# A change to a kernel

A Trainium2 kernel in raw Bass for eight cores. Each change is traced through the code before it is run; then its result is given, and at the end why.

## The inputs

From the reference program:

~~~python
kernel_name = 'mk_prb_d1_jaxref_1024_f3efc2'
def setup_inputs(seed: int = 0):
    np.random.seed(seed)
    _w = jnp.asarray
    def _L0_attn_setup():
        import jax, jax.numpy as jnp
        import numpy as np
        NUM_HEADS = 16
        DIM = 1024
        HARMONICS = 32
        B, L = (2, 2048)
        def holo_linear(x, basis, phase, amp):
            resonance = jnp.einsum('bli,hi->blh', x, basis)
            w = amp * jnp.cos(phase)
            return jnp.einsum('blh,oh->blo', resonance, w)
        key = jax.random.key(seed)
        ks = jax.random.split(key, 13)
        two_pi = 2.0 * np.pi
        def make_proj(k0, k1):
            basis = jax.random.normal(k0, (HARMONICS, DIM), dtype=jnp.float32)
            basis = basis / jnp.linalg.norm(basis, axis=1, keepdims=True)
            phase = jax.random.normal(k1, (DIM, HARMONICS), dtype=jnp.float32) * two_pi
            amp = jnp.ones((DIM, HARMONICS), dtype=jnp.float32) / HARMONICS
            return (basis, phase, amp)
        x = jax.random.normal(ks[0], (B, L, DIM), dtype=jnp.float32)
        bq, pq, aq = make_proj(ks[1], ks[2])
        bk, pk, ak = make_proj(ks[3], ks[4])
        bv, pv, av = make_proj(ks[5], ks[6])
        bo, po, ao = make_proj(ks[7], ks[8])
        return {'x': x, 'basis_q': bq, 'phase_q': pq, 'amp_q': aq, 'basis_k': bk, 'phase_k': pk, 'amp_k': ak, 'basis_v': bv, 'phase_v': pv, 'amp_v': av, 'basis_o': bo, 'phase_o': po, 'amp_o': ao}
    _L0_attn_in = _L0_attn_setup()
    def _L0_ffn_setup():
        import jax, jax.numpy as jnp
        import numpy as np
        B, S, D = (1, 2048, 1024)
        E, K, F = (8, 2, 1408)
        NS = 2
        SCALE = 2.5
        def _swiglu_mlp(x, wg, wu, wd):
            return jax.nn.silu(x @ wg) * (x @ wu) @ wd
        key = jax.random.key(seed)
        ks = jax.random.split(key, 8)
        s = 0.02
        return {'hidden_states': jax.random.normal(ks[0], (B, S, D), jnp.float32), 'gate_w': jax.random.normal(ks[1], (E, D), jnp.float32) * s, 'w_gate': jax.random.normal(ks[2], (E, D, F), jnp.float32) * s, 'w_up': jax.random.normal(ks[3], (E, D, F), jnp.float32) * s, 'w_down': jax.random.normal(ks[4], (E, F, D), jnp.float32) * s, 'sw_gate': jax.random.normal(ks[5], (D, F * NS), jnp.float32) * s, 'sw_up': jax.random.normal(ks[6], (D, F * NS), jnp.float32) * s, 'sw_down': jax.random.normal(ks[7], (F * NS, D), jnp.float32) * s}
    _L0_ffn_in = _L0_ffn_setup()
    _d = {
        "L0_attn_x": _L0_attn_in["x"],
        "L0_attn_basis_q": _L0_attn_in["basis_q"],
        "L0_attn_phase_q": _L0_attn_in["phase_q"],
        "L0_attn_amp_q": _L0_attn_in["amp_q"],
        "L0_attn_basis_k": _L0_attn_in["basis_k"],
        "L0_attn_phase_k": _L0_attn_in["phase_k"],
        "L0_attn_amp_k": _L0_attn_in["amp_k"],
        "L0_attn_basis_v": _L0_attn_in["basis_v"],
        "L0_attn_phase_v": _L0_attn_in["phase_v"],
        "L0_attn_amp_v": _L0_attn_in["amp_v"],
        "L0_attn_basis_o": _L0_attn_in["basis_o"],
        "L0_attn_phase_o": _L0_attn_in["phase_o"],
        "L0_attn_amp_o": _L0_attn_in["amp_o"],
        "L0_ffn_gate_w": _L0_ffn_in["gate_w"],
        "L0_ffn_w_gate": _L0_ffn_in["w_gate"],
        "L0_ffn_w_up": _L0_ffn_in["w_up"],
        "L0_ffn_w_down": _L0_ffn_in["w_down"],
        "L0_ffn_sw_gate": _L0_ffn_in["sw_gate"],
        "L0_ffn_sw_up": _L0_ffn_in["sw_up"],
        "L0_ffn_sw_down": _L0_ffn_in["sw_down"],
    }
    _x0 = _d["L0_attn_x"]
    _d["L0_attn_x"] = jax.random.normal(jax.random.fold_in(jax.random.key(seed), 1), (8, 2048, 1024), dtype=_x0.dtype)
    del _x0
    return _d
~~~

## The kernel

This version passes the check below. Parts that the changes do not touch are left out, as marked.

~~~python
import numpy as np
from contextlib import ExitStack
import concourse.bass as bass
import concourse.mybir as mybir
from concourse.bass_utils import run_bass_kernel_spmd
F32 = mybir.dt.float32
BF16 = mybir.dt.bfloat16
I32 = mybir.dt.int32
AF = mybir.ActivationFunctionType
ALU = mybir.AluOpType
AX = mybir.AxisListType.X
T = 2048
D = 1024
NC8 = 8
NT = 16
NTG = 4
NHEAD = 16
HARM = 32
E = 8
NFM = 11
NMOE = E * NFM
NFS = 22
NHID = NMOE + NFS
GSZ = 4
BIG = 100.0
EPS_LN = 1e-5
TWO_PI = 6.283185307179586
HALF_PI = 1.5707963267948966
INV_2PI = 1.0 / TWO_PI
PI_LO = 3.1415925
FBLK = ((0, 512), (512, 512), (1024, 384))
MT = NT
WPIECES = ((0, 1), (2, 3), (4,), (5,))
NG = NHEAD // 4
STEPS = [(qb, g, kc, pr) for qb in range(NTG) for g in range(NG)
         for kc in range(NT) for pr in range(2)]
NSTEP = len(STEPS)
NUNIT = NFS * NTG
FILL0, FILL1 = 30, 500
WDA = 8
def blocks_done(s):
    return max(0, min(4 * NUNIT, (s + 1 - FILL0) * 4 * NUNIT // (FILL1 - FILL0)))
def units_at(s, part):
    return [q // 4 for q in range(blocks_done(s - 1), blocks_done(s)) if q % 4 == part]
C_BQ, C_BK, C_BV, C_BO, C_GW, C_PH, C_AM, NPAR = 0, 256, 512, 768, 1024, 1088, 2112, 3136
SEM_NAMES = (
# ... lines 47 to 52 left out
    "t_st", "a_exp", "t_pv", "v_pv", "v_rn", "t_ro", "a_ro",
    "dws0", "dws1", "dwd", "t_xg", "a_th", "v_h", "t_xu", "v_gl",
    "dxa", "dxb", "t_dn", "v_o", "doa", "dob",
    "t_g", "t_u", "t_gt", "t_x0", "t_x1", "t_y", "a_si", "a_x0", "a_x1", "a_y",
    "v_g", "v_gt", "v_y", "d_g0", "g_scd", "dwe0", "dwe1",
) + tuple(f"d_g1_{e}" for e in range(8)) + tuple(f"d_sc_{e}" for e in range(8))
def build_nc():
    nc = bass.Bass("TRN2", target_bir_lowering=False)
    x_h = nc.dram_tensor("x", [T, D], F32, kind="ExternalInput")
    par_h = nc.dram_tensor("par", [128, NPAR], F32, kind="ExternalInput")
    w_gate_h = nc.dram_tensor("w_gate", [E, D, 1408], F32, kind="ExternalInput")
    w_up_h = nc.dram_tensor("w_up", [E, D, 1408], F32, kind="ExternalInput")
    w_down_h = nc.dram_tensor("w_down", [E, 1408, D], F32, kind="ExternalInput")
    sw_gate_h = nc.dram_tensor("sw_gate", [D, 2816], F32, kind="ExternalInput")
    sw_up_h = nc.dram_tensor("sw_up", [D, 2816], F32, kind="ExternalInput")
    sw_down_h = nc.dram_tensor("sw_down", [2816, D], F32, kind="ExternalInput")
    out_h = nc.dram_tensor("out", [T, D], F32, kind="ExternalOutput")
    xn_d = nc.dram_tensor("xn_d", [T, D], BF16, kind="Internal")
    list_d = nc.dram_tensor("list_d", [128 * 128, 2], F32, kind="Internal")
    def sb(name, shape, dtype, stack, side=None):
        if side is None:
            return stack.enter_context(nc.sbuf_tensor(name, shape, dtype))
        return stack.enter_context(nc.sbuf_tensor(name, shape, dtype, side=side))
    def pt(name, shape, dtype, stack):
        return stack.enter_context(nc.psum_tensor(name, shape, dtype))
# ... lines 78 to 87 left out
    list_sb = sb("list_sb", [128, 256], F32, so)
    tok_idx = sb("tok_idx", [128, 128], I32, so)
    ntile = sb("ntile", [128, 8], I32, so)
    w_bd = sb("w_bd", [128, D], BF16, so)
    reso4 = sb("reso4", [128, T], BF16, so)
    st1 = ExitStack()
    sb("scratch_gap", [128, 2 * T], BF16, st1)
    w_bf = sb("w_bf", [128, 4 * 256], BF16, st1)
    w_am = sb("w_am", [32, 512], BF16, st1)
    basq = sb("basq", [128, NC8 * HARM], BF16, st1)
# ... lines 98 to 150 left out
    g_all = sb("g_all", [128, NFS * T], BF16, st_g)
# ... lines 152 to 170 left out
    hg = [sb(f"hg{b}", [128, 512], F32, st_a) for b in range(2)]
# ... lines 172 to 174 left out
    p_f = [pt(f"p_f{b}", [128, 512], F32, st2p) for b in range(2)]
# ... lines 176 to 184 left out
    st4.close()
    st_g.close()
    st5 = ExitStack()
    xg0 = sb("xg0", [128, D], BF16, st5)
    xg1 = [sb(f"xg1_{b}", [128, D], BF16, st5) for b in range(2)]
    xgT0 = [sb(f"xgT0_{b}", [128, D], BF16, st5) for b in range(2)]
    xgT1 = [sb(f"xgT1_{b}", [128, D], BF16, st5) for b in range(2)]
    silu = [sb(f"silu{b}", [128, 512], BF16, st5) for b in range(2)]
    g_tm = [sb(f"g_tm{b}", [128, 1408], BF16, st5) for b in range(2)]
    gT = [sb(f"gT{b}", [128, 1408], BF16, st5) for b in range(2)]
    y_sb = [sb(f"y_sb{b}", [128, D], F32, st5) for b in range(2)]
    weg, weu, wed = [], [], []
    for b in range(2):
        side = "right" if b == 0 else None
        weg.append(sb(f"weg{b}", [128, NC8 * 1408], BF16, st5, side=side))
        weu.append(sb(f"weu{b}", [128, NC8 * 1408], BF16, st5, side=side))
        wed.append(sb(f"wed{b}", [128, NFM * D], BF16, st5))
    st5p = ExitStack()
    p_g = [pt(f"p_g{b}", [128, 512], F32, st5p) for b in range(2)]
    p_u = [pt(f"p_u{b}", [128, 512], F32, st5p) for b in range(2)]
    p_y = [pt(f"p_y{b}", [128, 512], F32, st5p) for b in range(2)]
    p_gt = pt("p_gt", [128, 1024], BF16, st5p)
    p_xt = pt("p_xt", [128, 1024], BF16, st5p)
    st5p.close()
    st5.close()
    so.close()
    def v3(th):
        return th.ap().rearrange("p (i e) -> p i e", e=8)
    def b3(th16):
        return bass.AP(th16, 0, [[16, 128], [1, 16], [0, 8]])
    def fm(th, c, tg):
        return th[:, c * T + tg * 512: c * T + tg * 512 + 512]
    def expert_tiles(eng, count, tile, rest):
        def go(t):
            tile(t)
            if t + 1 < MT:
                with eng.If_cmp(count, t + 1, "IS_GT"):
                    go(t + 1)
                with eng.Else():
                    rest(t + 1)
            else:
                rest(MT)
        go(0)
    def tile_counts(eng):
        regs = [eng.alloc_register(f"nt{e}_{eng.engine.name}") for e in range(E)]
        for e in range(E):
            eng.reg_load(regs[e], ntile[0:1, e:e + 1])
        return regs
    def slot_col(th, e, t, w=1):
        return th[:, (e * MT + t) * w:(e * MT + t + 1) * w]
    def weight_piece(e, j):
        b = e % 2
        if j < 4:
            dst, src = (weg[b], w_gate_h) if j < 2 else (weu[b], w_up_h)
            c0 = (j % 2) * 4
            return (dst.ap()[:, c0 * 1408:(c0 + 4) * 1408].rearrange("p (c f) -> p c f", c=4),
                    src[e, c0 * 128:(c0 + 4) * 128, :].rearrange("(c p) f -> p c f", p=128))
        f0, f1 = (0, 6) if j == 4 else (6, NFM)
        return (wed[b].ap()[:, f0 * D:f1 * D].rearrange("p (c f) -> p c f", c=f1 - f0),
                w_down_h[e, f0 * 128:f1 * 128, :].rearrange("(c p) f -> p c f", p=128))
    def wd_chunk(f):
        return (wd_a, f * D) if f < WDA else (wd_b, (f - WDA) * D)
    def tensor_program(te, S):
# ... lines 248 to 334 left out
        def scores(s):
            qb, g, kc, pr = STEPS[s]
            if s >= 2:
                te.wait_ge(S["a_exp"], s - 1)
            for j in range(2):
                r0 = 32 * (2 * pr + j)
                mm = te.matmul(p_s[pr][:, j * 512:(j + 1) * 512],
                               resk4[r0:r0 + 32, kc * 128:(kc + 1) * 128],
                               qp[r0:r0 + 32, g * T + qb * 512:g * T + qb * 512 + 512],
                               start=True, stop=True)
            mm.then_inc(S["t_st"], 1)
# ... lines 346 to 361 left out
        def gate_up_block(q):
# ... lines 363 to 370 left out
            elif part == 2 and m >= 1:
                te.wait_ge(S["v_gl"], m)
            ws = ws_g if part < 2 else ws_u
            for c in range(4 * (part % 2), 4 * (part % 2) + 4):
# ... lines 375 to 397 left out
        for tg in range(NTG):
# ... lines 399 to 407 left out
            mm.then_inc(S["t_ro"], 1)
        te.wait_ge(S["dwd"], 16)
        for i in range(NT):
            if i >= 2:
                te.wait_ge(S["v_o"], i - 1)
            for f in range(NFS):
                if i == 0 and f == WDA:
                    te.wait_ge(S["dwd"], 48)
                wd, off = wd_chunk(f)
                for half in range(2):
                    te.matmul(p_o[i % 2][:, half * 512:half * 512 + 512],
                              g_all[:, f * T + i * 128:f * T + i * 128 + 128],
                              wd[:, off + half * 512:off + half * 512 + 512],
                              start=(f == 0), stop=False)
            if i % 4 == 0:
                te.wait_ge(S["a_ro"], i // 4 + 1)
            for half in range(2):
                mm = te.matmul(p_o[i % 2][:, half * 512:half * 512 + 512],
                               reso4[:, i * 128:(i + 1) * 128],
                               w_bd[:, half * 512:half * 512 + 512], start=False, stop=True)
            mm.then_inc(S["t_dn"], 1)
        counts = tile_counts(te)
        te.wait_ge(S["v_o"], NT)
        def x_transposes(bank, src, done):
            for c in range(NC8):
                mm = te.transpose(bank[:, c * 128:(c + 1) * 128], src[:, c * 128:(c + 1) * 128],
                                  ident_bf[:])
            mm.then_inc(done, 1)
        te.wait_ge(S["d_g0"], 16)
        x_transposes(p_gt, xg0, S["t_x0"])
        for e in range(E):
            b = e % 2
            k0 = e * MT
            def tile(t):
                k = k0 + t
                if t == 0:
                    te.wait_ge(S["dwe0"] if b == 0 else S["dwe1"], 96 * (e // 2 + 1))
                    te.wait_ge(S["a_x0"], e + 1)
                    xT = xgT0[b]
                else:
                    te.wait_ge(S["a_x1"], 15 * e + t)
                    xT = xgT1[t % 2]
                def gate_up(blk):
                    n = 3 * k + blk
                    f0, fn = FBLK[blk]
                    if n >= 2:
                        te.wait_ge(S["a_si"], max(n - 1, 3 * k0))
                    for c in range(NC8):
                        mm = te.matmul(p_g[n % 2][:, 0:fn], xT[:, c * 128:(c + 1) * 128],
                                       weg[b][:, c * 1408 + f0:c * 1408 + f0 + fn],
                                       start=(c == 0), stop=(c == NC8 - 1))
                    mm.then_inc(S["t_g"], 1)
                    if n >= 2:
                        te.wait_ge(S["v_g"], max(n - 1, 3 * k0))
                    for c in range(NC8):
                        mm = te.matmul(p_u[n % 2][:, 0:fn], xT[:, c * 128:(c + 1) * 128],
                                       weu[b][:, c * 1408 + f0:c * 1408 + f0 + fn],
                                       start=(c == 0), stop=(c == NC8 - 1))
                    mm.then_inc(S["t_u"], 1)
                def g_transposes(blk, bank):
                    te.wait_ge(S["v_g"], 3 * k + blk + 1)
                    f0, fn = FBLK[blk]
                    for q in range(fn // 128):
                        mm = te.transpose(bank[:, q * 128:(q + 1) * 128],
                                          g_tm[k % 2][:, f0 + q * 128:f0 + (q + 1) * 128],
                                          ident_bf[:])
                    mm.then_inc(S["t_gt"], 1)
                def down(lo, hi):
                    for f in range(lo, hi):
                        for half in range(2):
                            mm = te.matmul(p_y[half][:, :], gT[k % 2][:, f * 128:(f + 1) * 128],
                                           wed[b][:, f * D + half * 512:f * D + half * 512 + 512],
                                           start=(f == 0), stop=(f == NFM - 1))
                            if f == NFM - 1:
                                mm.then_inc(S["t_y"], 1)
                gate_up(0)
                gate_up(1)
                if k >= 1:
                    te.wait_ge(S["v_gt"], 3 * k)
                if t >= 1:
                    te.wait_ge(S["a_x0"], min(e + 2, E))
                g_transposes(0, p_gt)
                gate_up(2)
                if k >= 1:
                    te.wait_ge(S["a_x1"], 15 * e + t)
                g_transposes(1, p_xt)
                te.wait_ge(S["v_gt"], 3 * k + 1)
                if k >= 1:
                    te.wait_ge(S["a_y"], k)
                    te.wait_ge(S["v_y"], k)
                down(0, 4)
                g_transposes(2, p_gt)
                te.wait_ge(S["v_gt"], 3 * k + 2)
                down(4, 8)
                if t + 1 < MT:
                    te.wait_ge(S[f"d_g1_{e}"], 16 * (t + 1))
                    x_transposes(p_xt, xg1[(t + 1) % 2], S["t_x1"])
                te.wait_ge(S["v_gt"], 3 * k + 3)
                if t == 0 and e + 1 < E:
                    te.wait_ge(S["d_g0"], 16 * (e + 2))
                    x_transposes(p_gt, xg0, S["t_x0"])
                down(8, NFM)
            def rest(n):
                te.wait_ge(S["t_y"], 2 * (k0 + n))
                if n < MT:
                    te.sem_inc(S["t_g"], 3 * (MT - n))
                    te.sem_inc(S["t_u"], 3 * (MT - n))
                    te.sem_inc(S["t_gt"], 3 * (MT - n))
                    te.sem_inc(S["t_y"], 2 * (MT - n))
                if n < MT - 1:
                    te.sem_inc(S["t_x1"], MT - 1 - n)
            expert_tiles(te, counts[e], tile, rest)
    def vector_program(v, S):
        own = 0
        def chain(inst):
            nonlocal own
            own += 1
            inst.then_inc(S["v_self"], 1)
# ... lines 526 to 532 left out
        def stats(i):
            b = i % 2
            v.wait_ge(S[f"dx{i % 4}"], 16 * (i // 4 + 1))
            chain(v.bn_stats(bst[b][:, 0:6], x_tm[i % 4][:, 0:512]))
            chain(v.bn_stats(bst[b][:, 6:12], x_tm[i % 4][:, 512:1024]))
            v.wait_ge(S["v_self"], own)
            v.bn_aggr(mv[b][:], bst[b][:]).then_inc(S["v_bn"], 1)
        def rstd_nbias(i):
            b = i % 2
            v.wait_ge(S["a_sd"], i + 1)
            if i >= 2:
                v.wait_ge(S["a_xn"], i - 1)
            chain(v.reciprocal(rstd[b][:], std[b][:]))
            v.wait_ge(S["v_self"], own)
            v.tensor_scalar(nbias[b][:], mv[b][:, 0:1], rstd[b][:], -1.0, ALU.mult,
                            ALU.mult).then_inc(S["v_nb"], 1)
        v.wait_ge(S["d_par"], 16)
        P = par[:, C_PH:C_PH + 1024]
# ... lines 551 to 567 left out
        v.tensor_scalar(cw_t[:], cw_t[:], PI_LO, -PI_LO, ALU.min,
                        ALU.max).then_inc(S["v_cwred"], 1)
        def col(c0, n):
            return par[:, c0:c0 + NC8 * n].rearrange("p (c h) -> p c h", c=NC8)
# ... lines 572 to 575 left out
        for dst, c0 in ((bask4, C_BK), (baso4, C_BO)):
# ... lines 577 to 582 left out
        v.tensor_copy(rhs_v[:, :, 8:16],
                      gwd.ap().rearrange("p (c h) -> p c h", c=NC8)).then_inc(S["v_params"], 1)
        v.wait_ge(S["a_sin"], 1)
        v.tensor_tensor(w_bf[:], cw_f[:], par[:, C_AM:C_AM + 1024],
                        ALU.mult).then_inc(S["v_w"], 1)
        stats(0)
        rstd_nbias(0)
# ... lines 590 to 597 left out
        def logits_out(i):
            v.wait_ge(S["t_g8"], i + 1)
            v.tensor_reduce(lg_all[:, i * 8:(i + 1) * 8],
                            bass.AP(p_g8[i % 2], 0, [[512, 128], [1, 8], [8, 2]]), AX, ALU.add)
            v.tensor_copy(resv[:, i * HARM:(i + 1) * HARM],
                          p_g8[i % 2][:, 16:48]).then_inc(S["v_lg"], 1)
        def project_out(tg):
            v.wait_ge(S["t_k"], tg + 1)
            v.tensor_copy(resk4[:, tg * 512:(tg + 1) * 512], p_q[0][:, :]).then_inc(S["v_k"], 1)
            for g in (0, 2):
                v.wait_ge(S["t_qp"], 4 * tg + g + 1)
                v.tensor_copy(qp[:, g * T + tg * 512:g * T + tg * 512 + 512],
                              p_q[0][:, :]).then_inc(S["v_qp"], 1)
            v.wait_ge(S["v_k"], tg + 1)
            chain(v.tensor_reduce(colmax[:, 4 + tg:5 + tg], resk4[:, tg * 512:(tg + 1) * 512], AX,
                                  ALU.max, apply_absolute_value=True))
        def q_max(tg):
            v.wait_ge(S["a_qp"], 2 * (tg + 1))
            v.wait_ge(S["v_qp"], 2 * (tg + 1))
            chain(v.tensor_reduce(
                colmax[:, tg:tg + 1],
                bass.AP(qp, tg * 512, [[NG * T, 128], [T, NG], [1, 512]]),
                mybir.AxisListType.XY, ALU.max, apply_absolute_value=True))
# ... lines 621 to 647 left out
        v.tensor_reduce(cm2[:], colmax.ap().rearrange("p (k t) -> p k t", k=2), AX,
                        ALU.max).then_inc(S["v_cm"], 1)
        v.wait_ge(S["t_cm"], 1)
        chain(v.tensor_reduce(mrow[:, 0:2], p_g8[0][0:1, 0:256].rearrange("p (k t) -> p k t", k=2),
                              AX, ALU.max))
        v.wait_ge(S["v_self"], own)
        v.tensor_tensor(mval[:], mrow[:, 0:1], mrow[:, 1:2], ALU.mult).then_inc(S["v_mval"], 1)
        v.wait_ge(S["t_bb"], 1)
        v.tensor_single_scalar(bias128[:], p_g8[0][:, 256:257], -4.0,
                               ALU.mult).then_inc(S["v_bias"], 1)
        v.wait_ge(S["v_lg"], NT)
        chain(v.tensor_reduce(m16[:], v3(lg_all), AX, ALU.max))
# ... lines 660 to 717 left out
        v.tensor_tensor(slot_ent.ap().rearrange("p (i e w) -> p i e w", e=8, w=2)[:, :, :, 1],
                        v3(comb_all), b3(rw16), ALU.mult).then_inc(S["v_comb"], 1)
        v.wait_ge(S["t_rk"], 2)
        chain(v.tensor_copy(rank[:], p_f[0][:, 0:128]))
# ... lines 722 to 731 left out
        chain(v.tensor_tensor(rank[:], rank[:], spos[:], ALU.subtract))
        v.tensor_single_scalar(ntile[:], nrow_i[:], 1, ALU.max).then_inc(S["v_nt"], 1)
        v.wait_ge(S["v_self"], own)
        chain(v.tensor_tensor(rank[:], rank[:], msk[:], ALU.mult))
# ... lines 736 to 750 left out
        def swish(m):
            b = m % 2
            v.wait_ge(S["a_th"], m + 1)
            if m >= 2:
                v.wait_ge(S["v_gl"], m - 1)
            v.scalar_tensor_tensor(hg[b][:], th[b][:], 1.0, p_f[0][:, :], ALU.add,
                                   ALU.mult).then_inc(S["v_h"], 1)
        def swiglu(m):
            b, f, tg = m % 2, m // NTG, m % NTG
            v.wait_ge(S["t_xu"], m + 1)
            v.wait_ge(S["v_h"], m + 1)
            v.scalar_tensor_tensor(g_all[:, f * T + tg * 512:f * T + tg * 512 + 512], hg[b][:],
                                   0.5, p_f[1][:, :], ALU.mult,
                                   ALU.mult).then_inc(S["v_gl"], 1)
        def take_pair(n, pr):
            r0 = 64 * pr
            v.wait_ge(S["t_pv"], 32 * n + 31 + pr)
            if n >= 1:
                v.wait_ge(S["v_rn"], n)
            v.tensor_copy(r_sb[r0:r0 + 64, :], p_pv[pr][r0:r0 + 64, :]).then_inc(S["v_pv"], 1)
            v.tensor_copy(z_sb[r0:r0 + 64, :],
                          p_pv[pr][64 - r0:128 - r0, :]).then_inc(S["v_pv"], 1)
        def invert(n, part):
            v.wait_ge(S["v_pv"], 4 * n + 4)
            if n >= 1:
                v.wait_ge(S["v_rn"], n)
            chain(v.reciprocal(rz[:, part * 128:part * 128 + 128],
                               z_sb[:, part * 128:part * 128 + 128]))
        def normalise(n):
            qb, g = n // NG, n % NG
            v.wait_ge(S["v_self"], own)
            v.wait_ge(S["t_pv"], 32 * n + 32)
            v.tensor_tensor(qp[:, g * T + qb * 512:g * T + qb * 512 + 512], r_sb[:], rz[:],
                            ALU.mult).then_inc(S["v_rn"], 1)
        v.wait_ge(S["dxn0"], 128)
        v.wait_ge(S["dxn1"], 128)
# ... lines 787 to 803 left out
        for i in range(NT):
            b = i % 2
            v.wait_ge(S["dxa"] if b == 0 else S["dxb"], 16 * (i // 2 + 1))
            if i >= 2:
                v.wait_ge(S["doa"] if b == 0 else S["dob"], 16 * (i // 2))
            v.wait_ge(S["t_dn"], i + 1)
            v.tensor_tensor(o4[b][:], x4[b][:], p_o[b][:, :], ALU.add).then_inc(S["v_o"], 1)
        counts = tile_counts(v)
        for e in range(E):
            k0 = e * MT
            def tile(t):
                k = k0 + t
                def glu(blk):
                    n = 3 * k + blk
                    f0, fn = FBLK[blk]
                    v.wait_ge(S["t_u"], n + 1)
                    v.wait_ge(S["a_si"], n + 1)
                    if blk == 0 and k >= 2:
                        v.wait_ge(S["t_gt"], max(3 * (k - 1), 3 * k0))
                    v.scalar_tensor_tensor(g_tm[k % 2][:, f0:f0 + fn], silu[n % 2][:, 0:fn],
                                           list_sb[:, 2 * k + 1:2 * k + 2],
                                           p_u[n % 2][:, 0:fn],
                                           ALU.mult, ALU.mult).then_inc(S["v_g"], 1)
                def g_copy(blk, bank):
                    f0, fn = FBLK[blk]
                    v.wait_ge(S["t_gt"], 3 * k + blk + 1)
                    if blk == 0 and k >= 2:
                        v.wait_ge(S["t_y"], max(2 * (k - 1), 2 * k0))
                    v.tensor_copy(gT[k % 2][:, f0:f0 + fn], bank[:, 0:fn]).then_inc(S["v_gt"], 1)
                glu(0)
                glu(1)
                g_copy(0, p_gt)
                glu(2)
                g_copy(1, p_xt)
                g_copy(2, p_gt)
                v.wait_ge(S["t_y"], 2 * k + 2)
                if t >= 2:
                    v.wait_ge(S[f"d_sc_{e}"], 16 * (t - 1))
                elif e >= 1:
                    v.wait_ge(S["g_scd"], e)
                v.tensor_copy(y_sb[k % 2][:, 512:1024], p_y[1][:, :]).then_inc(S["v_y"], 1)
            def rest(n):
                v.wait_ge(S["v_y"], k0 + n)
                if n < MT:
                    v.sem_inc(S["v_g"], 3 * (MT - n))
                    v.sem_inc(S["v_gt"], 3 * (MT - n))
                    v.sem_inc(S["v_y"], MT - n)
            expert_tiles(v, counts[e], tile, rest)
    def scalar_program(s, S):
        s.dma_start(par[:, :], par_h[:, :]).then_inc(S["d_par"], 16)
        s.wait_ge(S["v_cwred"], 1)
        s.activation(cw_f[:], cw_t[:], AF.Sin, scale=-1.0).then_inc(S["a_sin"], 1)
        def evict(i):
            b = i % 2
            s.wait_ge(S["t_th"], i + 1)
            s.activation(xnh_fm.ap().rearrange("p (c t) -> p c t", c=NC8)
                         [:, :, i * 128:(i + 1) * 128],
                         p_th[b].ap().rearrange("p (c t) -> p c t", c=NC8),
                         AF.Copy).then_inc(S["a_fm"], 1)
            s.wait_ge(S["t_tl"], i + 1)
            if i >= 2:
                s.wait_ge(S["t_g8"], i - 1)
            s.activation(xnl_t[b][:], p_tl[b][:, :], AF.Copy).then_inc(S["a_xl"], 1)
        def project_out(tg):
            s.wait_ge(S["t_rq"], tg + 1)
            if tg >= 2:
                s.wait_ge(S["t_qp"], 4 * (tg - 1))
            s.activation(resq[tg % 2][:], p_q[1][0:HARM, :], AF.Copy).then_inc(S["a_rq"], 1)
            for g in (1, 3):
                s.wait_ge(S["t_qp"], 4 * tg + g + 1)
                s.activation(qp[:, g * T + tg * 512:g * T + tg * 512 + 512], p_q[1][:, :],
                             AF.Copy).then_inc(S["a_qp"], 1)
        def std_dev(i):
            s.wait_ge(S["v_bn"], i + 1)
            if i >= 2:
                s.wait_ge(S["v_nb"], i - 1)
            s.activation(std[i % 2][:], mv[i % 2][:, 1:2], AF.Sqrt,
                         bias=epsln[:]).then_inc(S["a_sd"], 1)
# ... lines 882 to 913 left out
        for tg in range(NTG):
# ... lines 915 to 917 left out
        s.wait_ge(S["v_nt"], 1)
        counts = tile_counts(s)
        s.wait_ge(S["v_o"], NT)
        s.wait_ge(S["t_x0"], 1)
        s.activation(xgT0[0][:], p_gt[:, :], AF.Copy).then_inc(S["a_x0"], 1)
        for e in range(E):
            k0 = e * MT
            def tile(t):
                k = k0 + t
                for blk, (f0, fn) in enumerate(FBLK):
                    n = 3 * k + blk
                    s.wait_ge(S["t_g"], n + 1)
                    if n >= 2:
                        s.wait_ge(S["v_g"], max(n - 1, 3 * k0))
                    s.activation(silu[n % 2][:, 0:fn], p_g[n % 2][:, 0:fn],
                                 AF.Silu).then_inc(S["a_si"], 1)
                if t + 1 < MT:
                    s.wait_ge(S["t_x1"], 15 * e + t + 1)
                    if k >= 1:
                        s.wait_ge(S["t_u"], 3 * k)
                    s.activation(xgT1[(t + 1) % 2][:], p_xt[:, :], AF.Copy).then_inc(S["a_x1"], 1)
                if t == 0 and e + 1 < E:
                    s.wait_ge(S["t_x0"], e + 2)
                    s.activation(xgT0[(e + 1) % 2][:], p_gt[:, :], AF.Copy).then_inc(S["a_x0"], 1)
                s.wait_ge(S["t_y"], 2 * k + 1)
                if t >= 2:
                    s.wait_ge(S[f"d_sc_{e}"], 16 * (t - 1))
                elif e >= 1:
                    s.wait_ge(S["g_scd"], e)
                s.activation(y_sb[k % 2][:, 0:512], p_y[0][:, :], AF.Copy).then_inc(S["a_y"], 1)
            def rest(n):
                s.wait_ge(S["a_y"], k0 + n)
                if n < MT:
                    s.sem_inc(S["a_si"], 3 * (MT - n))
                    s.sem_inc(S["a_y"], MT - n)
                if n < MT - 1:
                    s.sem_inc(S["a_x1"], MT - 1 - n)
            expert_tiles(s, counts[e], tile, rest)
    def gpsimd_program(g, S):
        g.iota(iota2d[:, :], [[1, 128]], channel_multiplier=-1,
               allow_small_or_imprecise_dtypes=True).then_inc(S["g_iota"], 1)
# ... lines 959 to 964 left out
        def load_pair(p):
            b = p % 2
            for ws, src in ((ws_g[b], sw_gate_h), (ws_u[b], sw_up_h)):
                g.dma_start(ws.ap().rearrange("p (c f) -> p c f", c=NC8),
                            src[:, p * 256:(p + 1) * 256].rearrange("(c p) f -> p c f", p=128)
                            ).then_inc(S[f"dws{b}"], 16)
        def load_down(dst, f0, f1):
            g.dma_start(dst.rearrange("p (c f) -> p c f", c=f1 - f0),
                        sw_down_h[f0 * 128:f1 * 128, :].rearrange("(c p) f -> p c f", p=128)
                        ).then_inc(S["dwd"], 16)
        def scatter_slots(j0, j1):
            for j in range(j0, j1):
                g.indirect_dma_start(list_d[:, :],
                                     bass.IndirectOffsetOnAxis(ap=slot_addr[:, j:j + 1], axis=0),
                                     slot_ent[:, 2 * j:2 * j + 2], None).then_inc(S["d_ls"], 16)
        load_pair(0)
        load_pair(1)
# ... lines 982 to 984 left out
        scatter_slots(0, 32)
        for p in range(2, NFS // 2):
            g.wait_ge(S["t_xu"], 8 * (p - 1))
            load_pair(p)
            if p < 5:
                scatter_slots(32 * (p - 1), 32 * p)
        g.wait_ge(S["t_xu"], NUNIT)
        load_down(wd_b[:, 0:7 * D], WDA, WDA + 7)
        load_down(wd_b[:, 7 * D:14 * D], WDA + 7, NFS)
        g.wait_ge(S["v_rn"], NTG * NG)
        g.wait_ge(S["t_ro"], NTG)
        for j in range(4):
            dst, src = weight_piece(0, j)
            g.dma_start(dst, src).then_inc(S["dwe0"], 16)
        g.wait_ge(S["t_dn"], NT)
        g.wait_ge(S["v_idx"], 1)
        g.wait_ge(S["dxn0"], 128)
        g.wait_ge(S["dxn1"], 128)
        g.indirect_dma_start(xg0[:, :], None, xn_d[:, :],
                             bass.IndirectOffsetOnAxis(ap=slot_col(tok_idx, 0, 0), axis=0)
                             ).then_inc(S["d_g0"], 16)
        for j in (4, 5):
            dst, src = weight_piece(0, j)
            g.dma_start(dst, src).then_inc(S["dwe0"], 16)
        counts = tile_counts(g)
        g.wait_ge(S["v_o"], NT)
        g.wait_ge(S["doa"], 128)
        g.wait_ge(S["dob"], 128)
        for e in range(E):
            k0 = e * MT
            landed = S["dwe1"] if e % 2 == 0 else S["dwe0"]
            def load_next(t):
                if e + 1 < E:
                    for j in WPIECES[t]:
                        dst, src = weight_piece(e + 1, j)
                        g.dma_start(dst, src).then_inc(landed, 16)
            def tile(t):
                k = k0 + t
                if t + 1 < MT:
                    if k >= 1:
                        g.wait_ge(S["t_x1"], 15 * e + max(t - 1, 0))
                    g.indirect_dma_start(
                        xg1[(t + 1) % 2][:, :], None, xn_d[:, :],
                        bass.IndirectOffsetOnAxis(ap=slot_col(tok_idx, e, t + 1), axis=0)
                    ).then_inc(S[f"d_g1_{e}"], 16)
                if t == 0 and e + 1 < E:
                    g.wait_ge(S["t_x0"], e + 1)
                    g.indirect_dma_start(
                        xg0[:, :], None, xn_d[:, :],
                        bass.IndirectOffsetOnAxis(ap=slot_col(tok_idx, e + 1, 0), axis=0)
                    ).then_inc(S["d_g0"], 16)
                if t == 0 and e >= 1:
                    g.wait_ge(S["t_y"], 2 * k0)
                if t < len(WPIECES):
                    load_next(t)
                g.wait_ge(S["a_y"], k + 1)
                g.wait_ge(S["v_y"], k + 1)
                if t >= 1:
                    g.wait_ge(S[f"d_sc_{e}"], 16 * t)
                g.indirect_dma_start(
                    out_h[:, :], bass.IndirectOffsetOnAxis(ap=slot_col(tok_idx, e, t), axis=0),
                    y_sb[k % 2][:, :], None, compute_op=ALU.add).then_inc(S[f"d_sc_{e}"], 16)
            def rest(n):
                for t in range(n, len(WPIECES)):
                    load_next(t)
                g.wait_ge(S[f"d_sc_{e}"], 16 * n)
                g.sem_inc(S["g_scd"], 1)
            expert_tiles(g, counts[e], tile, rest)
    def sync_program(sy, S):
        for i in range(4):
            sy.dma_start(x_tm[i][:, :], x_h[i * 128:(i + 1) * 128, :]).then_inc(S[f"dx{i}"], 16)
        for i in range(NT):
            sy.wait_ge(S["v_xnh"], i + 1)
            sy.dma_start(xn_d[i * 128:(i + 1) * 128, :], xnh_tm[i % 2][:, :]
                         ).then_inc(S[f"dxn{i % 2}"], 16)
            if i + 4 < NT:
                sy.wait_ge(S["a_xn"], i + 1)
                sy.dma_start(x_tm[i % 4][:, :], x_h[(i + 4) * 128:(i + 5) * 128, :]
                             ).then_inc(S[f"dx{i % 4}"], 16)
        sy.wait_ge(S["d_ls"], 128 * 16)
        sy.dma_start(list_sb[:, :], list_d.ap().rearrange("(p r) w -> p (r w)", p=128)
                     ).then_inc(S["d_list"], 16)
        sy.wait_ge(S["t_xu"], NUNIT)
        for i in range(2):
            sy.dma_start(x4[i][:, :], x_h[i * 128:(i + 1) * 128, :]
                         ).then_inc(S["dxa"] if i == 0 else S["dxb"], 16)
        for i in range(NT):
            b = i % 2
            sy.wait_ge(S["v_o"], i + 1)
            if i + 2 < NT:
                sy.dma_start(x4[b][:, :], x_h[(i + 2) * 128:(i + 3) * 128, :]
                             ).then_inc(S["dxa"] if b == 0 else S["dxb"], 16)
            sy.dma_start(out_h[i * 128:(i + 1) * 128, :], o4[b][:, :]
                         ).then_inc(S["doa"] if b == 0 else S["dob"], 16)
        sy.wait_ge(S["doa"], 16 * (NT // 2))
        sy.wait_ge(S["dob"], 16 * (NT // 2))
    with ExitStack() as st_sem:
        S = {nm: st_sem.enter_context(nc.semaphore(nm)) for nm in SEM_NAMES}
# ... lines 1083 to 1089 left out
_NC_CACHE = None
def kernel(**inputs):
    global _NC_CACHE
    if _NC_CACHE is None:
        _NC_CACHE = build_nc()
# ... lines 1095 to 1104 left out
    def f32(name):
        return np.asarray(inputs["L0_attn_" + name], dtype=np.float32)
    def chunked(a, n):
        return a.reshape(NC8, 128, n).transpose(1, 0, 2).reshape(128, NC8 * n)
    def quarters(a):
        return a.reshape(4, 256, HARM).transpose(0, 2, 1).reshape(128, 256)
# ... lines 1111 to 1124 left out
~~~

## The check

Each version is built for the chip and then run in the instruction-level simulator with its race detector on. The run must end, and the outputs must be finite and agree with the reference within bounds. A version can fail by a data race, a semaphore race, a deadlock, NaN or inf, wrong values, a read of memory that it has not written, or a refusal by the build. The simulator fills memory that was never written with NaN and refuses most reads of bytes that still belong to an earlier tile.

## Change 1, to the kernel above

~~~diff
--- before.py
+++ after.py
@@ -30,6 +30,7 @@
 PI_LO = 3.1415925
 FBLK = ((0, 512), (512, 512), (1024, 384))
 MT = NT
+NEAR = 5
 WPIECES = ((0, 1), (2, 3), (4,), (5,))
 NG = NHEAD // 4
 STEPS = [(qb, g, kc, pr) for qb in range(NTG) for g in range(NG)
@@ -54,8 +55,9 @@
     "dws0", "dws1", "dwd", "t_xg", "a_th", "v_h", "t_xu", "v_gl",
     "dxa", "dxb", "t_dn", "v_o", "doa", "dob",
     "t_g", "t_u", "t_gt", "t_x0", "t_x1", "t_y", "a_si", "a_x0", "a_x1", "a_y",
-    "v_g", "v_gt", "v_y", "d_g0", "g_scd", "dwe0", "dwe1",
-) + tuple(f"d_g1_{e}" for e in range(8)) + tuple(f"d_sc_{e}" for e in range(8))
+    "v_g", "v_gt", "v_y", "d_g0", "d_g1", "d_g2", "g_scd",
+    "dwg0", "dwg1", "dwu0", "dwu1", "dwd0", "dwd1",
+) + tuple(f"d_gr_{e}" for e in range(8)) + tuple(f"d_sc_{e}" for e in range(8))
 def build_nc():
     nc = bass.Bass("TRN2", target_bir_lowering=False)
     x_h = nc.dram_tensor("x", [T, D], F32, kind="ExternalInput")
@@ -91,7 +93,6 @@
     w_bd = sb("w_bd", [128, D], BF16, so)
     reso4 = sb("reso4", [128, T], BF16, so)
     st1 = ExitStack()
-    sb("scratch_gap", [128, 2 * T], BF16, st1)
     w_bf = sb("w_bf", [128, 4 * 256], BF16, st1)
     w_am = sb("w_am", [32, 512], BF16, st1)
     basq = sb("basq", [128, NC8 * HARM], BF16, st1)
@@ -185,20 +186,21 @@
     st4.close()
     st_g.close()
     st5 = ExitStack()
-    xg0 = sb("xg0", [128, D], BF16, st5)
-    xg1 = [sb(f"xg1_{b}", [128, D], BF16, st5) for b in range(2)]
+    wed = [sb("wed0", [128, NFM * D], BF16, st5)]
+    xg0 = [sb(f"xg0_{b}", [128, D], BF16, st5) for b in range(2)]
+    xgn = [None] + [sb(f"xgn{b}", [128, D], BF16, st5) for b in (1, 2)]
+    xgr = [sb(f"xgr{b}", [128, D], BF16, st5) for b in range(2)]
     xgT0 = [sb(f"xgT0_{b}", [128, D], BF16, st5) for b in range(2)]
     xgT1 = [sb(f"xgT1_{b}", [128, D], BF16, st5) for b in range(2)]
     silu = [sb(f"silu{b}", [128, 512], BF16, st5) for b in range(2)]
     g_tm = [sb(f"g_tm{b}", [128, 1408], BF16, st5) for b in range(2)]
     gT = [sb(f"gT{b}", [128, 1408], BF16, st5) for b in range(2)]
     y_sb = [sb(f"y_sb{b}", [128, D], F32, st5) for b in range(2)]
-    weg, weu, wed = [], [], []
-    for b in range(2):
-        side = "right" if b == 0 else None
-        weg.append(sb(f"weg{b}", [128, NC8 * 1408], BF16, st5, side=side))
-        weu.append(sb(f"weu{b}", [128, NC8 * 1408], BF16, st5, side=side))
-        wed.append(sb(f"wed{b}", [128, NFM * D], BF16, st5))
+    weg = [sb("weg0", [128, NC8 * 1408], BF16, st5, side="right")]
+    weu = [sb("weu0", [128, NC8 * 1408], BF16, st5, side="right")]
+    weg.append(sb("weg1", [128, NC8 * 1408], BF16, st5))
+    weu.append(sb("weu1", [128, NC8 * 1408], BF16, st5))
+    wed.append(sb("wed1", [128, NFM * D], BF16, st5))
     st5p = ExitStack()
     p_g = [pt(f"p_g{b}", [128, 512], F32, st5p) for b in range(2)]
     p_u = [pt(f"p_u{b}", [128, 512], F32, st5p) for b in range(2)]
@@ -214,17 +216,44 @@
         return bass.AP(th16, 0, [[16, 128], [1, 16], [0, 8]])
     def fm(th, c, tg):
         return th[:, c * T + tg * 512: c * T + tg * 512 + 512]
-    def expert_tiles(eng, count, tile, rest):
-        def go(t):
+    def expert_tiles(eng, e, count, tile, rest):
+        def at(mark):
+            return f"{eng.engine.name}_e{e}_{mark}"
+        tile(0)
+        for t in range(1, NEAR):
+            eng.br_cmp(count, t, at(f"t{t}"), at(f"r{t}"), "IS_GT")
+            nc.switch_bb(at(f"t{t}"))
             tile(t)
-            if t + 1 < MT:
-                with eng.If_cmp(count, t + 1, "IS_GT"):
-                    go(t + 1)
-                with eng.Else():
-                    rest(t + 1)
-            else:
-                rest(MT)
-        go(0)
+        eng.br_cmp(count, NEAR, at("far"), at(f"r{NEAR}"), "IS_GT")
+        for n in (NEAR, NEAR - 1):
+            nc.switch_bb(at(f"r{n}"))
+            rest(n)
+            eng.br(at("join"))
+        nc.switch_bb(at("join"))
+        def far_tiles():
+            for n in range(1, NEAR - 1):
+                nc.switch_bb(at(f"r{n}"))
+                rest(n)
+                eng.br(at("join"))
+            nc.switch_bb(at("far"))
+            for t in range(NEAR, MT):
+                tile(t)
+                if t + 1 < MT:
+                    eng.br_cmp(count, t + 1, at(f"t{t + 1}"), at(f"r{t + 1}"), "IS_GT")
+                    nc.switch_bb(at(f"t{t + 1}"))
+            rest(MT)
+            eng.br(at("join"))
+            for n in range(NEAR + 1, MT):
+                nc.switch_bb(at(f"r{n}"))
+                rest(n)
+                eng.br(at("join"))
+        return far_tiles
+    def far_tail(eng, far):
+        done = f"{eng.engine.name}_end"
+        eng.br(done)
+        for far_tiles in far:
+            far_tiles()
+        nc.switch_bb(done)
     def tile_counts(eng):
         regs = [eng.alloc_register(f"nt{e}_{eng.engine.name}") for e in range(E)]
         for e in range(E):
@@ -416,7 +445,7 @@
                 wd, off = wd_chunk(f)
                 for half in range(2):
                     te.matmul(p_o[i % 2][:, half * 512:half * 512 + 512],
-                              g_all[:, f * T + i * 128:f * T + i * 128 + 128],
+                              g_all[:, (i * NFS + f) * 128:(i * NFS + f + 1) * 128],
                               wd[:, off + half * 512:off + half * 512 + 512],
                               start=(f == 0), stop=False)
             if i % 4 == 0:
@@ -434,14 +463,15 @@
                                   ident_bf[:])
             mm.then_inc(done, 1)
         te.wait_ge(S["d_g0"], 16)
-        x_transposes(p_gt, xg0, S["t_x0"])
+        x_transposes(p_gt, xg0[0], S["t_x0"])
+        far = []
         for e in range(E):
             b = e % 2
             k0 = e * MT
-            def tile(t):
+            def tile(t, e=e, k0=k0, b=b):
                 k = k0 + t
                 if t == 0:
-                    te.wait_ge(S["dwe0"] if b == 0 else S["dwe1"], 96 * (e // 2 + 1))
+                    te.wait_ge(S[f"dwg{b}"], 32 * (e // 2 + 1))
                     te.wait_ge(S["a_x0"], e + 1)
                     xT = xgT0[b]
                 else:
@@ -459,6 +489,8 @@
                     mm.then_inc(S["t_g"], 1)
                     if n >= 2:
                         te.wait_ge(S["v_g"], max(n - 1, 3 * k0))
+                    if t == 0 and blk == 0:
+                        te.wait_ge(S[f"dwu{b}"], 32 * (e // 2 + 1))
                     for c in range(NC8):
                         mm = te.matmul(p_u[n % 2][:, 0:fn], xT[:, c * 128:(c + 1) * 128],
                                        weu[b][:, c * 1408 + f0:c * 1408 + f0 + fn],
@@ -495,19 +527,25 @@
                 if k >= 1:
                     te.wait_ge(S["a_y"], k)
                     te.wait_ge(S["v_y"], k)
+                if t == 0:
+                    te.wait_ge(S[f"dwd{b}"], 32 * (e // 2 + 1))
                 down(0, 4)
                 g_transposes(2, p_gt)
                 te.wait_ge(S["v_gt"], 3 * k + 2)
                 down(4, 8)
                 if t + 1 < MT:
-                    te.wait_ge(S[f"d_g1_{e}"], 16 * (t + 1))
-                    x_transposes(p_xt, xg1[(t + 1) % 2], S["t_x1"])
+                    if t < 2:
+                        te.wait_ge(S[f"d_g{t + 1}"], 16 * (e + 1))
+                        x_transposes(p_xt, xgn[t + 1], S["t_x1"])
+                    else:
+                        te.wait_ge(S[f"d_gr_{e}"], 16 * (t - 1))
+                        x_transposes(p_xt, xgr[(t + 1) % 2], S["t_x1"])
                 te.wait_ge(S["v_gt"], 3 * k + 3)
                 if t == 0 and e + 1 < E:
                     te.wait_ge(S["d_g0"], 16 * (e + 2))
-                    x_transposes(p_gt, xg0, S["t_x0"])
+                    x_transposes(p_gt, xg0[(e + 1) % 2], S["t_x0"])
                 down(8, NFM)
-            def rest(n):
+            def rest(n, e=e, k0=k0):
                 te.wait_ge(S["t_y"], 2 * (k0 + n))
                 if n < MT:
                     te.sem_inc(S["t_g"], 3 * (MT - n))
@@ -516,7 +554,8 @@
                     te.sem_inc(S["t_y"], 2 * (MT - n))
                 if n < MT - 1:
                     te.sem_inc(S["t_x1"], MT - 1 - n)
-            expert_tiles(te, counts[e], tile, rest)
+            far.append(expert_tiles(te, e, counts[e], tile, rest))
+        far_tail(te, far)
     def vector_program(v, S):
         own = 0
         def chain(inst):
@@ -759,9 +798,11 @@
             b, f, tg = m % 2, m // NTG, m % NTG
             v.wait_ge(S["t_xu"], m + 1)
             v.wait_ge(S["v_h"], m + 1)
-            v.scalar_tensor_tensor(g_all[:, f * T + tg * 512:f * T + tg * 512 + 512], hg[b][:],
-                                   0.5, p_f[1][:, :], ALU.mult,
-                                   ALU.mult).then_inc(S["v_gl"], 1)
+            v.scalar_tensor_tensor(
+                bass.AP(g_all, (4 * tg * NFS + f) * 128, [[NFS * T, 128], [NFS * 128, 4], [1, 128]]),
+                hg[b].ap().rearrange("p (i t) -> p i t", i=4), 0.5,
+                p_f[1].ap().rearrange("p (i t) -> p i t", i=4), ALU.mult,
+                ALU.mult).then_inc(S["v_gl"], 1)
         def take_pair(n, pr):
             r0 = 64 * pr
             v.wait_ge(S["t_pv"], 32 * n + 31 + pr)
@@ -809,9 +850,10 @@
             v.wait_ge(S["t_dn"], i + 1)
             v.tensor_tensor(o4[b][:], x4[b][:], p_o[b][:, :], ALU.add).then_inc(S["v_o"], 1)
         counts = tile_counts(v)
+        far = []
         for e in range(E):
             k0 = e * MT
-            def tile(t):
+            def tile(t, e=e, k0=k0):
                 k = k0 + t
                 def glu(blk):
                     n = 3 * k + blk
@@ -842,13 +884,14 @@
                 elif e >= 1:
                     v.wait_ge(S["g_scd"], e)
                 v.tensor_copy(y_sb[k % 2][:, 512:1024], p_y[1][:, :]).then_inc(S["v_y"], 1)
-            def rest(n):
+            def rest(n, e=e, k0=k0):
                 v.wait_ge(S["v_y"], k0 + n)
                 if n < MT:
                     v.sem_inc(S["v_g"], 3 * (MT - n))
                     v.sem_inc(S["v_gt"], 3 * (MT - n))
                     v.sem_inc(S["v_y"], MT - n)
-            expert_tiles(v, counts[e], tile, rest)
+            far.append(expert_tiles(v, e, counts[e], tile, rest))
+        far_tail(v, far)
     def scalar_program(s, S):
         s.dma_start(par[:, :], par_h[:, :]).then_inc(S["d_par"], 16)
         s.wait_ge(S["v_cwred"], 1)
@@ -920,9 +963,10 @@
         s.wait_ge(S["v_o"], NT)
         s.wait_ge(S["t_x0"], 1)
         s.activation(xgT0[0][:], p_gt[:, :], AF.Copy).then_inc(S["a_x0"], 1)
+        far = []
         for e in range(E):
             k0 = e * MT
-            def tile(t):
+            def tile(t, e=e, k0=k0):
                 k = k0 + t
                 for blk, (f0, fn) in enumerate(FBLK):
                     n = 3 * k + blk
@@ -945,14 +989,15 @@
                 elif e >= 1:
                     s.wait_ge(S["g_scd"], e)
                 s.activation(y_sb[k % 2][:, 0:512], p_y[0][:, :], AF.Copy).then_inc(S["a_y"], 1)
-            def rest(n):
+            def rest(n, e=e, k0=k0):
                 s.wait_ge(S["a_y"], k0 + n)
                 if n < MT:
                     s.sem_inc(S["a_si"], 3 * (MT - n))
                     s.sem_inc(S["a_y"], MT - n)
                 if n < MT - 1:
                     s.sem_inc(S["a_x1"], MT - 1 - n)
-            expert_tiles(s, counts[e], tile, rest)
+            far.append(expert_tiles(s, e, counts[e], tile, rest))
+        far_tail(s, far)
     def gpsimd_program(g, S):
         g.iota(iota2d[:, :], [[1, 128]], channel_multiplier=-1,
                allow_small_or_imprecise_dtypes=True).then_inc(S["g_iota"], 1)
@@ -991,48 +1036,50 @@
         g.wait_ge(S["t_xu"], NUNIT)
         load_down(wd_b[:, 0:7 * D], WDA, WDA + 7)
         load_down(wd_b[:, 7 * D:14 * D], WDA + 7, NFS)
+        def load_piece(e, j):
+            dst, src = weight_piece(e, j)
+            g.dma_start(dst, src).then_inc(S[f"dw{'gguudd'[2 * (j // 2)]}{e % 2}"], 16)
+        def gather(dst, e, t, done):
+            g.indirect_dma_start(dst[:, :], None, xn_d[:, :],
+                                 bass.IndirectOffsetOnAxis(ap=slot_col(tok_idx, e, t), axis=0)
+                                 ).then_inc(S[done], 16)
         g.wait_ge(S["v_rn"], NTG * NG)
         g.wait_ge(S["t_ro"], NTG)
         for j in range(4):
-            dst, src = weight_piece(0, j)
-            g.dma_start(dst, src).then_inc(S["dwe0"], 16)
-        g.wait_ge(S["t_dn"], NT)
+            load_piece(0, j)
+        g.wait_ge(S["t_dn"], 4)
+        for j in (4, 5):
+            load_piece(0, j)
+        g.wait_ge(S["t_dn"], 8)
         g.wait_ge(S["v_idx"], 1)
         g.wait_ge(S["dxn0"], 128)
         g.wait_ge(S["dxn1"], 128)
-        g.indirect_dma_start(xg0[:, :], None, xn_d[:, :],
-                             bass.IndirectOffsetOnAxis(ap=slot_col(tok_idx, 0, 0), axis=0)
-                             ).then_inc(S["d_g0"], 16)
-        for j in (4, 5):
-            dst, src = weight_piece(0, j)
-            g.dma_start(dst, src).then_inc(S["dwe0"], 16)
+        gather(xg0[0], 0, 0, "d_g0")
+        gather(xgn[1], 0, 1, "d_g1")
+        gather(xgn[2], 0, 2, "d_g2")
+        gather(xg0[1], 1, 0, "d_g0")
         counts = tile_counts(g)
         g.wait_ge(S["v_o"], NT)
         g.wait_ge(S["doa"], 128)
         g.wait_ge(S["dob"], 128)
+        far = []
         for e in range(E):
             k0 = e * MT
-            landed = S["dwe1"] if e % 2 == 0 else S["dwe0"]
-            def load_next(t):
+            def load_next(t, e=e):
                 if e + 1 < E:
                     for j in WPIECES[t]:
-                        dst, src = weight_piece(e + 1, j)
-                        g.dma_start(dst, src).then_inc(landed, 16)
-            def tile(t):
+                        load_piece(e + 1, j)
+            def tile(t, e=e, k0=k0, load_next=load_next):
                 k = k0 + t
-                if t + 1 < MT:
-                    if k >= 1:
-                        g.wait_ge(S["t_x1"], 15 * e + max(t - 1, 0))
-                    g.indirect_dma_start(
-                        xg1[(t + 1) % 2][:, :], None, xn_d[:, :],
-                        bass.IndirectOffsetOnAxis(ap=slot_col(tok_idx, e, t + 1), axis=0)
-                    ).then_inc(S[f"d_g1_{e}"], 16)
-                if t == 0 and e + 1 < E:
+                if t == 0 and e + 2 < E:
                     g.wait_ge(S["t_x0"], e + 1)
-                    g.indirect_dma_start(
-                        xg0[:, :], None, xn_d[:, :],
-                        bass.IndirectOffsetOnAxis(ap=slot_col(tok_idx, e + 1, 0), axis=0)
-                    ).then_inc(S["d_g0"], 16)
+                    gather(xg0[e % 2], e + 2, 0, "d_g0")
+                if t in (1, 2) and e + 1 < E:
+                    g.wait_ge(S["t_x1"], 15 * e + t)
+                    gather(xgn[t], e + 1, t, f"d_g{t}")
+                if 1 <= t and t + 2 < MT:
+                    g.wait_ge(S["t_x1"], 15 * e + (t if t >= 3 else 0))
+                    gather(xgr[t % 2], e, t + 2, f"d_gr_{e}")
                 if t == 0 and e >= 1:
                     g.wait_ge(S["t_y"], 2 * k0)
                 if t < len(WPIECES):
@@ -1044,12 +1091,21 @@
                 g.indirect_dma_start(
                     out_h[:, :], bass.IndirectOffsetOnAxis(ap=slot_col(tok_idx, e, t), axis=0),
                     y_sb[k % 2][:, :], None, compute_op=ALU.add).then_inc(S[f"d_sc_{e}"], 16)
-            def rest(n):
+            def rest(n, e=e, k0=k0, load_next=load_next):
                 for t in range(n, len(WPIECES)):
                     load_next(t)
+                if n <= 2 and e + 1 < E:
+                    g.wait_ge(S["t_x1"], 15 * (e + 1))
+                    for t in range(n, 3):
+                        g.wait_ge(S[f"d_g{t}"], 16 * (e + 1))
+                        gather(xgn[t], e + 1, t, f"d_g{t}")
+                ahead = min(n - 1, MT - 3)
+                if ahead >= 1:
+                    g.wait_ge(S[f"d_gr_{e}"], 16 * ahead)
                 g.wait_ge(S[f"d_sc_{e}"], 16 * n)
                 g.sem_inc(S["g_scd"], 1)
-            expert_tiles(g, counts[e], tile, rest)
+            far.append(expert_tiles(g, e, counts[e], tile, rest))
+        far_tail(g, far)
     def sync_program(sy, S):
         for i in range(4):
             sy.dma_start(x_tm[i][:, :], x_h[i * 128:(i + 1) * 128, :]).then_inc(S[f"dx{i}"], 16)
~~~

### Trace

1. Hunks in order.
- `NEAR = 5` is added.
- Semaphores `dwe0/1` and `d_g1_{e}` are replaced by `d_g1`, `d_g2`, `dwg/dwu/dwd{b}` and `d_gr_{e}`.
- `scratch_gap` (8 KiB per partition) leaves `st1`.
- `st5` is reordered: `wed0` first, then `xg0[2]`, `xgn[1..2]`, `xgr[2]`. This adds three 2 KiB buffers.
- `expert_tiles` is rewritten with `br_cmp` and `switch_bb`; the far blocks are emitted in `far_tail`.
- Tensor: new `g_all` index, split weight waits, new gather waits.
- Vector: `swiglu` writes `g_all` in token-major layout; closures are bound by default arguments.
- Scalar: closures are bound the same way.
- GpSimd: `wed0` loads after `t_dn` 4, four gathers go out after `t_dn` 8, and the in-loop gathers run ahead.

2. Layout of `g_all`. Does the writer match the reader? The writer has offset `(4*tg*NFS+f)*128`, four steps of `NFS*128`, and 128 elements each. The reader takes `(i*NFS+f)*128` with i = 4·tg + j. For tg=3, f=21, j=3 the start is (15·22+21)·128 = 44928 and the end is 45056 = `NFS*T`. The indices agree and stay inside the row. The later step 2816 fits 16 bits.

3. Early writes over `g_all`. Token tile i now occupies 22·256 = 5632 bytes.
- `wed0` is 11·1024·2 = 22528 bytes, exactly four token tiles, loaded after `t_dn` ≥ 4.
- The six gather buffers take 12288 bytes and end at 34816. That is below eight tiles (45056), and `t_dn` ≥ 8 covers them.
- If `st5` starts at the base of `g_all`, every overwritten byte has been read by the down matmuls that `t_dn` counts.
- The allocation lines between `st1` and `g_all` are left out, so neither that base nor the effect of removing `scratch_gap` can be computed.

4. Control flow. With count 1, `tile(0)` branches to `r1`, which is emitted in `far_tiles`, and jumps back to `join`. With count 5 the path is `t4` then `r5`. With count 16 it is `far`, tiles 5 to 15, then `rest(16)`. Labels `r1`–`r3`, `r4`, `r5` and `r6`–`r15` are each defined once. The deferred closures carry `e`, `k0` and `b` as defaults, and `count` is a parameter of `expert_tiles`, so late emission uses the right expert. Backward branches to `join` go through builder code that is not printed.

5. Weight semaphores. `'gguudd'[2*(j//2)]` gives g for j=0,1, u for j=2,3 and d for j=4,5. Each semaphore gets 2·16 = 32 per expert of its parity, and the tensor engine waits for `32*(e//2+1)`, the full sum of both DMAs. The loads for expert e+2 into the same buffer are issued in expert e+1, after `g.wait_ge(S["t_y"], 2 * k0)`. That wait follows every matmul of expert e, which closes both the reuse of the buffer and the count.

6. `d_g1` and `d_g2`. In `tile(1)` of expert e, the gather into `xgn[1]` follows `t_x1 ≥ 15e+1`. That is the transpose of `xgn[1]` in tile 0, itself behind `d_g1 ≥ 16(e+1)`. In `rest(n)` with n ≤ 2, an explicit `d_g{t} ≥ 16(e+1)` precedes the gather. Each semaphore therefore has one DMA in flight at a time. For n=1, `t_x1` reaches 15e+1 plus `MT-1-n` = 14, giving 15(e+1), so the wait in `rest` is satisfiable.

7. `d_gr_{e}`. GpSimd gathers token tile t+2 into `xgr[t%2]`, and the tensor engine in tile t reads tile t+1 from `xgr[(t+1)%2]` after `16*(t-1)`.
- Gather 1 (t=1) goes to `xgr[1]` after `t_x1 ≥ 15e`.
- Gather 2 (t=2) follows `t_x1 ≥ 15e+2` from the `xgn[2]` branch, which comes from tensor tile 1 and does not cover gather 1.
- Before gather 2, GpSimd tile 1 waits `a_y ≥ k+1` for tile 1 only, so tensor tile 2's wait of 16 need not have passed.
- Gathers 1 and 2 can thus both be in flight on `d_gr_{e}` while the tensor engine waits for 16. This is a second instance of the pattern in step 8, met later, for experts with at least three tiles.

8. `d_g0` before the loop. The new prologue issues

`gather(xg0[0], 0, 0, "d_g0")`, then the gathers on `d_g1` and `d_g2`, then `gather(xg0[1], 1, 0, "d_g0")`

with no wait between the first and the fourth. The tensor engine has `te.wait_ge(S["d_g0"], 16)` followed by `x_transposes(p_gt, xg0[0], S["t_x0"])`.

Is 16 reached only by the first gather? The Trainium skill, page "DMA: Bandwidth & Descriptors", states that each of the 16 engines posts +1 on its own. It also states that with two DMAs in flight on one semaphore, the later DMA's early completions can fill the count before the earlier one has fully landed. Issue order on the queue gives no completion order across engines.

So the value 16 can be made of increments from both gathers. In the old code the second `d_g0` gather stood behind `g.wait_ge(S["t_x0"], e + 1)`, which ordered it after the tensor wait of 16 and the transposes. That wait now guards only the gather for e+2. No printed line orders the second increment after the wait at 16, and this holds for every input.

9. `d_g0` in the loop. At e=0, t=0, the gather of expert 2 into `xg0[0]` follows `t_x0 ≥ 1`, which closes the reuse of `xg0[0]`. The tensor wait `d_g0 ≥ 32` comes late in tile 0, while the third increment (to 48) is ordered only after the wait at 16. The ambiguity therefore repeats at 32.

10. Scatter and `y_sb`. The `d_sc_{e}` waits and `g_scd` are unchanged. The added `d_gr_{e} ≥ 16*ahead` in `rest` counts the gathers issued for t = 1 to min(n−1, 13). That equals `ahead`, so it is satisfiable and no deadlock arises here.

11. Space. The growth is 6 KiB in `st5` against 8 KiB removed from `st1`. The total cannot be formed from the printed lines.

12. Weighing. The layout, the weight counts and the branch labels close. The overlay on `g_all` closes by the byte counts if the bases coincide, which is not visible. The fault present on every input is the pair of prologue gathers sharing `d_g0` under a wait of 16, met at the first expert transpose. It can surface as a read of `xg0[0]` unordered with its DMA, but its root is a wait that different increments can meet. An unseen overlap from the early loads or the removed gap would come earlier, but is only possible. The forecast is failure by a semaphore race on `d_g0`.

Verdict before the run: it fails with a semaphore race (chance of passing: 7 in 100).

### Result

The version failed with a semaphore race.

~~~text
SemaphoreRace: PE (I-7322) waits for semaphore $184 d_g0 >= 16, which can be met by Pool (I-31865) (incremented it to 16) and also by Pool (I-31871) (incremented it to 32): on hardware the wait may pass after either.
~~~

## Trying a fix

Step 8 names this fault: I-31865 and I-31871 are the two prologue gathers on `d_g0`, and PE's wait is for 16. Steps 9 and 7 name its repeats. Each later gather must follow its predecessor's landing; Pool waits, as `rest` uses for `xgn`, supply that without new semaphores.

~~~diff
--- before.py
+++ after.py
@@ -1058,4 +1058,5 @@
         gather(xgn[1], 0, 1, "d_g1")
         gather(xgn[2], 0, 2, "d_g2")
+        g.wait_ge(S["d_g0"], 16)
         gather(xg0[1], 1, 0, "d_g0")
         counts = tile_counts(g)
@@ -1074,4 +1075,5 @@
                 if t == 0 and e + 2 < E:
                     g.wait_ge(S["t_x0"], e + 1)
+                    g.wait_ge(S["d_g0"], 16 * (e + 2))
                     gather(xg0[e % 2], e + 2, 0, "d_g0")
                 if t in (1, 2) and e + 1 < E:
@@ -1080,4 +1082,6 @@
                 if 1 <= t and t + 2 < MT:
                     g.wait_ge(S["t_x1"], 15 * e + (t if t >= 3 else 0))
+                    if t >= 2:
+                        g.wait_ge(S[f"d_gr_{e}"], 16 * (t - 1))
                     gather(xgr[t % 2], e, t + 2, f"d_gr_{e}")
                 if t == 0 and e >= 1:
~~~

Every new increment of `d_g0` or `d_gr_{e}` now follows all increments that the tensor engine's earlier waits count. Each Pool wait asks only for gathers already issued, so it closes no cycle. No semaphore or byte is added. The remaining risk is a fault hidden by this one: the unseen base of `g_all` under the early loads, the removed gap, or a branch path. The early loads match the byte counts, so passing is more likely than not. Chance of passing: 80 in 100.

The patched version passed the check.

The run confirms that the three Pool waits clear the race; no run tested them singly, and the patched version was not run on a chip. The sentence before the run that each later gather must follow its predecessor's landing is too strict: one semaphore per buffer would also do. They cure the fault but give up overlap: Pool holds each such gather, and what it issues next, until the gather before it on that semaphore lands. Left as it was: if expert 7 has one tile, no printed line waits for its `d_g2` gather.

## Why change 1 failed

The deciding rule comes from the Trainium skill, page "DMA: Bandwidth & Descriptors": only the full increment of a DMA shows that its data landed, and two DMAs in flight on one semaphore can fill a count together. A later increment is safe if it is ordered after the wait, or after the increments that the wait counted. Before the change `g.wait_ge(S["t_x0"], e + 1)` gave the first order. A chip would be harmed too: the transposes could read stale rows of `xg0[0]` (not run).

The trace in hindsight. Step 8 decided it, with the right pair, wait value and rule.

One clause of step 7 is too wide: "Gather 2 (t=2) follows `t_x1 ≥ 15e+2`". That branch needs `e + 1 < E`, so for e=7 the wait is only 15·7 = 105. The finding of step 7 stands by the code, though no message reported it, and the patched version orders those gathers too.

Steps 3, 4 and 11 rested on left-out allocation lines or unprinted builder code. The simulator ran the failing version, so the build had accepted the space and the branch labels. The patched version keeps the overlay on `g_all` and the removal of `scratch_gap`, and it passed, which settles them for the simulator only.

To carry over. When a change prefetches further ahead so that two DMAs can be in flight at once, check whether they share a completion semaphore. A wait below their joint total needs the later DMA ordered after that wait or after the increments that it counts, or one semaphore per buffer.
